# A change to a kernel

A Trainium2 kernel in raw Bass. Each change is traced through the code before it is run; then its result is given, and at the end why.

## The inputs

From the reference program:

~~~python
kernel_name = 'mk_flamingo_gated_d2_seqx_r2_f53e9f'
~~~

The reference program's inputs, by name, type and shape:

~~~text
x: float32 [8, 512, 512]
ctx_1024: float32 [8, 120, 512]
mask_BxS2_ik0: int32 [8, 120]
g_xattn: float32 [2]
g_ffn: float32 [2]
L0_xattn_W_q: float32 [512, 512]
L0_xattn_W_k: float32 [512, 512]
L0_xattn_W_v: float32 [512, 512]
L0_xattn_W_o: float32 [512, 512]
L0_ffn_Wc: float32 [512, 32, 4]
L0_ffn_bc: float32 [32, 4]
L0_ffn_W1: float32 [32, 4, 512, 32]
L0_ffn_b1: float32 [32, 4, 32]
L0_ffn_W2: float32 [32, 4, 512, 32]
L0_ffn_b2: float32 [32, 4, 512]
L1_xattn_Wq: float32 [512, 512]
L1_xattn_bq: float32 [512]
L1_xattn_Wk: float32 [512, 512]
L1_xattn_bk: float32 [512]
L1_xattn_Wv: float32 [512, 512]
L1_xattn_bv: float32 [512]
L1_xattn_Wo: float32 [512, 512]
L1_xattn_bo: float32 [512]
L1_ffn_W_r: float32 [512, 512]
L1_ffn_W_k: float32 [512, 512]
L1_ffn_W_v: float32 [512, 512]
L1_ffn_mu_r: float32 [512]
L1_ffn_mu_k: float32 [512]
~~~

## The kernel

This version passes the check below. Parts that the changes do not touch are left out, as marked.

~~~python
from collections import namedtuple
from contextlib import ExitStack
import concourse.bass as bass
import numpy as np
from concourse import mybir
ALU = mybir.AluOpType
ACT = mybir.ActivationFunctionType
AX = mybir.AxisListType
F32 = mybir.dt.float32
F32R = mybir.dt.float32r
I32 = mybir.dt.int32
P = 128
B, T, D = 8, 512, 512
S2 = 120
H, DK = 16, 32
C = D // P
NT = T // P
HJ = P // DK
ES, EF, G = 128, 32, 32
NG = B * T // G
GB = T // G
GT = P // G
NTILE = B * NT
# ... lines 24 to 30 left out
def f(ap):
    return ap.bitcast(F32)
EARLY_BYTES = 56800
KB = 1024
# ... lines 35 to 45 left out
FFN_ROOMS = [("a1_wqh", (0, 16 * KB), "f_wh0 f_wl0"), ("a1_pr", (0, 16 * KB), "f_wh1 f_wl1"),
             ("a1_rp", (0, 32 * KB), "f_x4"), ("a1_xn", (0, 8 * KB), "f_mix"), ("a1_permb", (0, 8 * KB), "f_xn"),
             ("a1_x", (2 * X_SPAN, 8 * KB), "f_dif"), ("a1_x", (X_SPAN, 8 * KB), "f_xmkh"),
             ("a1_xth", (-32, 16 * KB + 32), "f_xt f_xmkl"), ("a1_qh", (0, 8 * KB), "f_xmrh"),
             ("a1_ql", (0, 8 * KB), "f_xmrl"), ("a1_bc", (0, 16 * KB), "f_wh2 f_wl2"),
             ("a1_woh", (0, 16 * KB), "f_kh f_kl"), ("a1_ath", (0, 8 * KB), "f_th"), ("a1_atl", (0, 8 * KB), "f_ka f_kk"),
             ("a1_pvs", (0, 4 * KB), "f_tmp"), ("e_b1", (0, 400), "f_mu f_gate f_stats f_mv f_mark f_ve f_rstd")]
# ... lines 53 to 61 stand in the diff
Prepared = namedtuple("Prepared", "load_x load_weight load_constants high_parts low_parts tanh_gate power first_token "
                                  "mixes_low transposed mixes_high norm_first mixes_first transposes banks_back")
class Place:
    def __init__(self, nc, start, end):
        self.nc, self.here, self.end, self.at = nc, start, end, {}
    def __call__(self, name, shape, dt=F32):
        at = -(-self.here // 32) * 32
        self.here = at + 4 * int(np.prod(shape[1:]))
        assert self.here <= self.end, (name, self.here - self.end)
        self.at[name] = at
        return self.nc.alloc_sbuf_tensor_at(name, shape, dt, offset=at)
    def over(self, name, shape, other, dt=F32):
        return self.nc.alloc_sbuf_tensor_at(name, shape, dt, offset=self.at[other])
class Steps:
    def __init__(self, eng, sem, base=0):
        self.eng, self.sem, self.base, self.n = eng, sem, base, 0
    def count(self, ins):
        ins.then_inc(self.sem, 1)
        self.n += 1
    def link(self, ins):
        self.count(ins)
        self.eng.wait_ge(self.sem, self.base + self.n)
class Semaphores:
    def __init__(self, nc):
        self.nc, self.held = nc, []
    def __call__(self, name):
        self.held.append(self.nc.alloc_semaphore(name=name))
# ... lines 89 to 97 left out
def three_passes(pe, out, lhs, rhs, ready=None):
# ... lines 99 to 105 left out
    return last
def keys_and_values(nc, sb, sem, bank, ctx_t, weights, biases, mask, mask_t, x, kh_d, kl_d, v_d, norms_d, following):
    N = B * S2
    HALF = N // 2
# ... lines 110 to 125 stand in the diff
    full = [sem(f"kv_full{i}") for i in range(NB)]
    ctx_in, bias_in = [sem(f"kv_ctx_in{c}") for c in range(C)], sem("kv_bias_in")
    w_in = [sem(f"kv_w_in{i}") for i in range(4)]
# ... lines 129 to 156 stand in the diff
        def load_x(j):
            sp.dma_start(xb[:, j % NX], x[j].rearrange("(t p) d -> p t d", p=P)).then_inc(x_in[j % NX], 16)
        def store_norm(j):
            sp.wait_ge(rstd_done, j + 1)
            sp.dma_start(norms_d[j], norms[:, j]).then_inc(norm_st[min(j, 2)], 16)
        def store_k(lay, u):
            n, m, half = 8 * lay + u, u // 2, u % 2
            rows, cols = slice(m * P, (m + 1) * P), slice(half * HALF, (half + 1) * HALF)
            sp.wait_ge(k_lo, n + 1)
            sp.dma_start(kh_d[lay][rows, cols], f(kh[:, n % NK, :])).then_inc(k_st[n % NK], 16)
            sp.dma_start(kl_d[lay][rows, cols], f(kl[:, n % NK, :])).then_inc(k_st[n % NK], 16)
        def store_v(lay, u):
            n = 8 * lay + u
            sp.wait_ge(v_done, n + 1)
            sp.dma_start(v_d[lay][u * S2:(u + 1) * S2, :], vo[:, n % NV, :]).then_inc(v_st[n % NV], 16)
        load_w(0)
        for c in range(C):
# ... lines 174 to 185 stand in the diff
                    sp.wait_ge(full[b], 2)
# ... lines 187 to 219 stand in the diff
            sp.wait_ge(v_st[i], 16 * 16 // NV)
        sp.wait_ge(norm_st[2], 16 * (B - 2))
    def gpsimd(pool):
        steps = Steps(pool, pchain)
# ... lines 224 to 246 stand in the diff
        def high_parts(i):
# ... lines 248 to 307 stand in the diff
            dve.drain().then_inc(held_done, 1)
# ... lines 309 to 327 stand in the diff
            steps.count(dve.memset(mark[:, :], 0.0))
            for t in range(NT):
                ins = dve.bn_stats(stats[:, t, :], xb[:, j % NX, t, :])
            steps.link(ins)
            steps.count(dve.memset(mark[:, :], 0.0))
            for t in range(NT):
                ins = dve.bn_aggr(mv[:, t, :], stats[:, t, :])
            steps.link(ins)
            if j:
                dve.wait_ge(rstd_done, j)
            dve.tensor_scalar(norms[:, j, 0, :], mv[:, :, 0], 1.0, None, ALU.mult)
            dve.tensor_scalar(ve[:, :], mv[:, :, 1], EPS, None, ALU.add).then_inc(ve_done, 1)
# ... lines 340 to 401 stand in the diff
        self.nc, self.rooms, self.places = nc, rooms, {}
        self.before = {name: at for place in before for name, at in place.at.items()}
    @property
    def at(self):
        return {name: at for place in self.places.values() for name, at in place.at.items()}
    def __call__(self, name, shape, dt=F32):
        for of, (skip, size), names in self.rooms:
# ... lines 409 to 413 left out
    def over(self, name, shape, other, dt=F32):
        return self.nc.alloc_sbuf_tensor_at(name, shape, dt, offset=self.at[other])
class Uses:
    def __init__(self, before, turn, last, after=(), first=None):
        self.before, self.turn, self.last, self.after = before, turn, last, after
# ... lines 419 to 428 left out
            return at
        if known and i == B:
            return at + len(self.first) + len(self.turn) * (B - 2) + len(self.last)
        return i * len(self.turn) + (at + len(self.first) - len(self.turn))
# ... lines 433 to 443 stand in the diff
                 ["score"] * 3 + ["bc"])
# ... lines 445 to 451 stand in the diff
    TW = (("t", TB), ("w", W))
    MT = (("m", M), ("t", TB))
    FOUR = (*TW, ("v", V), ("m", M))
    n_ = lambda s: f"a{lay}_{s}"
    shapes = dict(
        wqh=([P, C, D], F32R), wql=([P, C, D], F32R), woh=([P, C, D], F32R), wol=([P, C, D], F32R),
        kl=([P, C, S2], F32R), mpick=([P, C, S2], F32R), kbd=([P, C, HJ * S2], F32R), vals=([S2, D + 1], F32),
        pick=([S2, C, C, DK], F32), bc=([P, C, C, P], F32R), mx=([P, NT, HJ, DK], F32), ident=([P, P], F32),
        mhalf=([P, NT], F32), gate=([P, 2], F32), part=([P, 1], F32), stats=([P, NT, 6], F32), mv=([P, NT, 2], F32),
# ... lines 461 to 480 left out
    wqh, wql, woh, wol, kl, mpick, kbd, v, pick, bc, mx, ident, mhalf, gate, part, stats, mv, mark, ve, rstd, qh, ql, \
        xth, xtl, pr, ath, atl, pvs, mt, rs, rx, xn, xs = (tile[n] for n in (
# ... lines 483 to 488 left out
    if route:
        xr, mr, wch, wcl, bcol, tie, lg, gmax, perm, chosen = (tile[n] for n in (
# ... lines 491 to 499 left out
    bank = dict(zip(names, eight))
    full, free = {k: sem(n_("full_" + k)) for k in names}, {k: sem(n_("free_" + k)) for k in names}
    x_in, x_st = sem(n_("x_in")), sem(n_("x_st"))
    k_in, kbd_in, v_in = sem(n_("k_in")), sem(n_("kbd_in")), sem(n_("v_in"))
    w_in = [sem(n_(f"w_in{i}")) for i in range(3)]
    c_in = sem(n_("c_in"))
    w_hi, w_lo = [sem(n_(f"w_hi{i}")) for i in range(2)], [sem(n_(f"w_lo{i}")) for i in range(2)]
    const = sem(n_("const"))
    e_hi, e_lo, gated = sem(n_("e_hi")), sem(n_("e_lo")), sem(n_("gated"))
    ve_done, rstd_done = sem(n_("ve_done")), sem(n_("rstd_done"))
    xt_hi, q_hi, a_hi, a_lo = (sem(n_(s)) for s in ("xt_hi", "q_hi", "a_hi", "a_lo"))
    dchain, fchain = sem(n_("dchain")), sem(n_("fchain"))
# ... lines 512 to 522 left out
    prior = lambda i: None if first_turn(i) else i - 1
# ... lines 524 to 533 left out
    def load_x(sp, j):
        sp.dma_start(xs[:, place_of(j)], tokens(io["x"][j])).then_inc(x_in, 16)
# ... lines 536 to 539 left out
        cols = bass.ds(j * S2, S2)
        src = io["kh"].rearrange("(c j p) s -> j p c s", p=DK, j=HJ)
# ... lines 542 to 548 left out
        of = 0 if isinstance(j, int) and j < HALF else 1
        src = io["rp"][of].rearrange("u (c j a t) s d -> (u c) s j t a d", c=2, a=GT, t=NT)
# ... lines 551 to 556 left out
    def load_output_weight(sp):
        sp.dma_start(raw_o[:, :, :], rows(io["wo"])).then_inc(w_in[1], 16)
# ... lines 559 to 577 left out
        steps = Steps(pool, fchain, CONST_STEPS[n][0] if n in CONST_STEPS else 0)
# ... lines 579 to 619 left out
    def spread_tables(pool):
        steps = Steps(pool, fchain, CONST_STEPS[0][1] - 1)
# ... lines 622 to 629 left out
        for q in range(C):
            for d in range(2):
                steps.link(pool.affine_select(out=spread[:, :, q], in_=spread[:, :, q], compare_op=ALU.not_equal,
                                              fill=1.0, base=-8 * q - d, pattern=[[-2, C], [-DK, HJ], [0, DK]],
# ... lines 634 to 654 left out
    def low_parts(eng, i):
        hi, lo, raw = ((wqh, wql, raw_q), (woh, wol, raw_o))[i]
        for c in range(C):
            eng.wait_ge(w_hi[i], c + 1)
            eng.tensor_tensor(lo[:, c], raw[:, c], f(hi[:, c]), ALU.subtract).then_inc(w_lo[i], 1)
    def first_norm(pool, j, cs):
        by_token = mr[:, :].rearrange("q (p a t) -> q a t p", a=2, t=NT)
        mean, rstd_ = by_token[:, 0], by_token[:, 1]
        of = lambda c: xr[:, c].rearrange("q (t p) -> q t p", p=P)
        for c in cs:
            pool.wait_ge(xr_in, 32 * (j + 1))
            pool.tensor_tensor(of(c), of(c), mean, ALU.subtract).then_inc(centred, 1)
        for c in cs:
            pool.wait_ge(centred, C * j + c + 1)
            pool.tensor_tensor(of(c), of(c), rstd_, ALU.mult).then_inc(scaled, 1)
    def first_norm_high(act, j, cs=range(C)):
        for c in cs:
            act.wait_ge(scaled, C * j + c + 1)
            act.activation(xth[:, c], xr[:, c], ACT.Copy).then_inc(xt_hi, 1)
    def first_norm_low(dve, j, cs=range(C)):
        for c in cs:
# ... lines 676 to 682 stand in the diff
    def turned(i, c):
        if i is not None:
            return f"s{c}", S.n(i, "ln1", 0)
        return FOUR[c][0], FOUR[c][1].n(None, "ln1", 0)
    def load_behind(sp, u):
        if u == 6:
            sp.wait_ge(front.cleared, 1)
        if u == 7:
# ... lines 691 to 694 left out
            sp.dma_start(bq[:, :], io["bq"]).then_inc(c_in, 16)
# ... lines 696 to 814 left out
        def power(count):
            pool.wait_ge(ve_done, count + 1)
            pool.tensor_tensor(rstd[:, :], ve[:, :], mhalf[:, :], ALU.pow).then_inc(rstd_done, 1)
# ... lines 818 to 864 left out
    def scalar(act, step_of=None):
# ... lines 866 to 870 left out
        def second_norm(i, cs):
            for c in cs:
                k, uses = TW[c % 2]
                act.wait_ge(full[k], uses.n(i, "ln2", c // 2) + 1)
                act.activation(ath[:, c], bank[k][:, :], ACT.Copy).then_inc(yt_hi, 1)
        def queries(i, ms):
            for m in ms:
                k, uses = WV[m % 2]
                act.wait_ge(full[k], uses.n(i, "q", m // 2) + 1)
                act.activation(qh[:, m], bank[k][:, :], ACT.Identity,
                               bias=bq[:, m:m + 1] if merge else 0.0).then_inc(q_hi, 1)
        def negated_max(i):
            act.wait_ge(full["t"], TB.n(i, "mt", 0) + 1)
            act.activation(mt[:, :], bank["t"][:, :], ACT.Copy, scale=-1.0).then_inc(free["t"], 1)
        def choices_out(i):
            last = isinstance(i, int) and i == B
            act.wait_ge(full["t"], TB.n(i, "chosen", 0) + 1)
            if not last and not (isinstance(i, int) and i == 1):
# ... lines 889 to 898 stand in the diff
            def exp(h):
                g, k = h // HJ, f"s{h % HJ}"
                act.wait_ge(full[k], (S.n(i, "score", g - 1) if g else S.n(prior(i), "score", -1)) + 1)
# ... lines 902 to 905 left out
            def values(g):
                act.wait_ge(full["v"], V.n(i, "pv", g) + 1)
                act.activation(pvs[:, g], bank["v"][:, :], ACT.Copy).then_inc(free["v"], 1)
# ... lines 909 to 966 left out
        def behind(act, p):
            if p == 20:
                act.wait_ge(front.cleared, 1)
            if p == 22:
                act.wait_ge(w_in[2], 16)
                act.activation(b2h[:, :], b2[:, :], ACT.Copy).then_inc(e_hi, 1)
                act.wait_ge(c_in, 16 * 3)
                act.activation(gate[:, :], gate[:, :], ACT.Tanh).then_inc(gated, 1)
            if p == MERGE_AT:
                query_weights_high(act)
            if p == NORM_AT:
                turned_high(None, range(C))
            if p in QUERIES_AT:
                queries(None, (QUERIES_AT.index(p),))
            if p == ROWS_AT:
                negated_max(None)
# ... lines 983 to 998 left out
    def vector(dve, step_of=None):
        steps = Steps(dve, dchain)
# ... lines 1001 to 1012 left out
        def apply(x, count, to=xn):
# ... lines 1014 to 1035 left out
        def second_norm(i, cs):
            for c in cs:
                k = TW[c % 2][0]
                dve.wait_ge(yt_hi, C * (i - 1) + c + 1)
                dve.tensor_tensor(atl[:, c], bank[k][:, :], f(ath[:, c]), ALU.subtract).then_inc(free[k], 1)
        def queries(j, ms):
            for m in ms:
                k = WV[m % 2][0]
                dve.wait_ge(q_hi, C * j + m + 1)
                src, dst = bank[k][:, :], ql[:, m]
                if merge:
                    ins = dve.scalar_tensor_tensor(out=dst, in0=src, scalar=bq[:, m:m + 1], in1=f(qh[:, m]),
                                                   op0=ALU.add, op1=ALU.subtract)
# ... lines 1049 to 1072 stand in the diff
            if p == 26:
                steps = Steps(dve, dchain)
                dve.wait_ge(const, 1)
                steps.link(dve.tensor_reduce(part[:, :], ident[:, :].rearrange("p (a b) -> p b a", b=2)[:, 1, :], AX.X,
# ... lines 1077 to 1079 left out
                dve.tensor_tensor(b2l[:, :], b2[:, :], f(b2h[:, :]), ALU.subtract).then_inc(e_lo, 1)
                dve.wait_ge(gated, 1)
# ... lines 1082 to 1191 left out
    def tensor(pe, banks_read=None, step_of=None):
# ... lines 1193 to 1221 left out
        def queries(i, m):
            k, uses = WV[m % 2]
            pe.wait_ge(free[k], uses.n(i, "q", m // 2))
            cols = slice(m * P, (m + 1) * P)
            three_passes(pe, bank[k][:, :], lambda c: (wqh[:, c, cols], wql[:, c, cols]),
                         lambda c: (xth[:, c, :], xtl[:, c, :]),
                         first_ready(i) if m == 0 else None).then_inc(full[k], 1)
        def max_tile(i, j, r, t):
            k, use = max_bank(i, r, t)
            pe.wait_ge(free[k], use)
            if t == 0:
                pe.wait_ge(q_hi, C * j + r + 1)
            pe.matmul(bank[k][:, 0:HJ * S2], qh[:, r, t * P:(t + 1) * P], kbd[:, r, :], start=True, stop=True)\
              .then_inc(full[k], 1)
        def max_rows(i):
            for t in range(NT):
                k, use = max_bank(i, C - 1, t)
                pe.wait_ge(free[k], use + 1)
            pe.wait_ge(free["t"], TB.n(i, "mt", 0))
            for t in range(NT):
                last = pe.transpose(bank["t"][:, t * P:(t + 1) * P], mx[:, t].rearrange("p a m -> p (a m)"),
                                    ident[:, :])
            last.then_inc(full["t"], 1)
# ... lines 1245 to 1261 left out
        def merge_tile(i, j, t):
# ... lines 1263 to 1266 left out
            out, cols = bank[k], slice(t * P, (t + 1) * P)
# ... lines 1268 to 1275 left out
        def behind(pe, p):
# ... lines 1277 to 1285 left out
            if p in QUERIES_AT:
                m = QUERIES_AT.index(p)
                if m == 0:
                    pe.wait_ge(w_lo[0], C)
                queries(None, m)
            if p in MAXIMA_AT:
                r = MAXIMA_AT.index(p)
                if r == 0:
                    pe.wait_ge(kbd_in, 16 * HJ)
                for t in range(NT):
                    max_tile(None, 0, r, t)
            if p == ROWS_AT:
                max_rows(None)
            if p == 2 * EK - 1:
# ... lines 1300 to 1320 stand in the diff
            three_passes(pe, bank["t"][:, :], lambda c: (wch[:, c, :], wcl[:, c, :]),
                         lambda c: (ath[:, c, :], atl[:, c, :]), second_ready(i)).then_inc(full["t"], 1)
        def choices(i):
            pe.wait_ge(permed, i)
            pe.wait_ge(free["t"], TB.n(i, "chosen", 0))
# ... lines 1326 to 1328 left out
        def turn(i):
# ... lines 1330 to 1410 left out
            for t in range(NT):
                k, uses = WV[t % 2]
                pe.wait_ge(free[k], uses.n(i, "o", t // 2))
                out, cols = bank[k][:, :], slice(t * P, (t + 1) * P)
# ... lines 1415 to 1430 left out
        if route:
# ... lines 1432 to 1446 left out
            pe.wait_ge(free["t"], TB.n(B, "chosen", 0) + 1)
            after[0].gather(pe, 0, 7)
    def banks_free(pe):
        for k, uses in WV:
            pe.wait_ge(free[k], uses.n(B - 1, "o", 1) + 1)
    if merge:
        return Engines(sync, gpsimd, scalar, vector, tensor), banks_free, ident, mhalf, \
# ... lines 1454 to 1460 stand in the diff
    WG, WE = EK // 4, 4 * EJ
    SETS, TS = NTILE // 4, 4
    RB, RO, KS, RW = 6, 4, 8, 4
# ... lines 1464 to 1469 left out
    chosen = sb["weights"]("e_chosen", [P, NTILE, ES])
    flat = gt[0][:, :, :].rearrange("p e n -> p (e n)")
    ring = [x[:, :, :].rearrange("p n d -> p (n d)").rearrange("p (q e d) -> p q e d", e=EJ, d=D) for x in (chosen, xc[1])]
# ... lines 1473 to 1506 left out
        sp.dma_start(chosen[:, tiles], io["chosen"][:, tiles]).then_inc(chosen_in[q], 16)
# ... lines 1508 to 1709 left out
def feed_forward(nc, tile, sem, eight, ident, mhalf, io):
# ... lines 1711 to 1719 left out
    wh, wl = ([tile(f"f_{n}{i}", [P, C, D], F32R) for i in range(3)] for n in ("wh", "wl"))
    raws = [tile.over(f"f_raw{i}", [P, C, D], f"f_wl{i}") for i in range(3)]
    mu, gate = tile("f_mu", [P, 2, C]), tile("f_gate", [P, 1])
# ... lines 1723 to 1726 left out
    ve, rstd = tile("f_ve", [P, NT]), tile("f_rstd", [P, NT])
# ... lines 1728 to 1731 left out
    kh, kl = tile("f_kh", [P, C, T], F32R), tile("f_kl", [P, C, T], F32R)
    th, tmp = tile("f_th", [P, NT, D]), tile("f_tmp", [P, 2, D])
    bank = {k: eight[i] for k, i in BANK.items()}
    full, free = {k: sem(k + "_full") for k in BANK}, {k: sem(k + "_free") for k in BANK}
    w_in, c_in, x_in, x_st = [sem(f"f_w_in{i}") for i in range(3)], sem("f_c_in"), sem("f_x_in"), sem("f_x_st")
    w_hi, w_lo = [sem(f"f_w_hi{i}") for i in range(3)], [sem(f"f_w_lo{i}") for i in range(3)]
    const, gated = sem("f_const"), sem("f_gated")
    ve_done, rstd_done, xn_done = sem("f_ve_done"), sem("f_rstd_done"), sem("f_xn_done")
    stored = sem("f_stored")
    mixed, mix_hi, mix_lo = ([sem(f"f_{n}{a}") for a in "kr"] for n in ("mixed", "mix_hi", "mix_lo"))
    squared, k_hi, k_lo = sem("f_squared"), sem("f_k_hi"), sem("f_k_lo")
    dchain, fchain, out_done = sem("f_dchain"), sem("f_fchain"), sem("f_out_done")
    def load_x(sp, j):
        sp.dma_start(x4[:, j % 4], io["x"][j].rearrange("(t p) d -> p t d", p=P)).then_inc(x_in, 16)
# ... lines 1746 to 1755 left out
    def low_parts(eng, i):
        for c in range(C):
            eng.wait_ge(w_hi[i], c + 1)
            eng.tensor_tensor(wl[i][:, c], raws[i][:, c], f(wh[i][:, c]), ALU.subtract).then_inc(w_lo[i], 1)
# ... lines 1760 to 1762 left out
    def power(pool, j):
        pool.wait_ge(ve_done, j + 1)
        pool.tensor_tensor(rstd[:, :], ve[:, :], mhalf[:, :], ALU.pow).then_inc(rstd_done, 1)
# ... lines 1766 to 1785 left out
    def norm(dve, steps, x, j):
        steps.count(dve.memset(mark[:, :], 0.0))
        for t in range(NT):
            ins = dve.bn_stats(stats[:, t, :], x[:, t, :])
        steps.link(ins)
        steps.count(dve.memset(mark[:, :], 0.0))
        for t in range(NT):
            ins = dve.bn_aggr(mv[:, t, :], stats[:, t, :])
        steps.link(ins)
        dve.tensor_scalar(ve[:, :], mv[:, :, 1], EPS, None, ALU.add).then_inc(ve_done, 1)
        dve.wait_ge(rstd_done, j + 1)
        for t in range(NT):
            dve.tensor_scalar(xn[:, t, :], x[:, t, :], mv[:, t, 0:1], rstd[:, t:t + 1], ALU.subtract, ALU.mult)\
               .then_inc(xn_done, 1)
# ... lines 1800 to 1889 left out
        steps = Steps(dve, dchain, LN_STEPS + C)
# ... lines 1891 to 1919 left out
    def tensor(pe, banks_read):
        pe.wait_ge(w_lo[0], C)
        def turn(i):
# ... lines 1923 to 1940 left out
            for t in range(NT):
                cols = slice(t * P, (t + 1) * P)
# ... lines 1943 to 1951 left out
def build(nc, a, out):
    def dram(name, shape, dt=F32):
        return nc.dram_tensor(name, shape, dt).ap()
    N = B * S2
# ... lines 1956 to 1970 left out
    with ExitStack() as ctx:
        eight = [ctx.enter_context(nc.psum_tensor(f"b{i}", [P, 512], F32)) for i in range(8)]
        sem = Semaphores(nc)
        base, split, top = nc.sbuf_base, nc.sbuf_base + EARLY_BYTES, nc.sbuf_top
        WQ = 4 * 2 * C * D
        spaces = dict(late=Place(nc, split, top), weights=Place(nc, base, split), tables=Place(nc, base + 32 + WQ, split))
        behind, later = [], []
        ex, begun, front = experts(nc, spaces, sem, eight, dict(
            chosen=chosen_d, xn=xn_d.rearrange("b (t p) d -> (b t) p d", p=P), w1=a["w1"], b1=a["b1"], w2=a["w2"],
            rp=rp_d), behind)
        mine = len(sem.held)
        l0, ahead = attention(nc, 0, first, Place(nc, base, split), Place(nc, split, top), sem, eight, [begun],
                              turned_place=Place(nc, top - 8 * KB, top - 4 * KB + 32))
        kv, banks_read = keys_and_values(nc, Place(nc, split, top), sem, eight, a["ctx_t"],
                                         [a["k0"], a["v0"], a["k1"], a["v1"]], [a["bk"], a["bv"]], a["mask"],
                                         a["mask_t"], a["x"], kh_d, kl_d, v_d, norms_d, ahead)
        numbers = sem.passed(mine, len(sem.held))
        tiles = Tiles(nc, spaces.values(), SECOND_ROOMS)
        l1, banks_free, ident, mhalf, prologue = attention(nc, 1, second, tiles, tiles, sem, eight, later, front)
        behind.append(prologue)
        last_tiles = Tiles(nc, [*spaces.values(), *tiles.places.values()], FFN_ROOMS)
        ffn, prepared = feed_forward(nc, last_tiles, sem, eight, ident, mhalf, third)
# ... lines 1993 to 2061 left out
~~~

## The check

Each version is built for the chip and then run in the instruction-level simulator with its race detector on. The run must end, and the outputs must be finite and agree with the reference within bounds. A version can fail by a data race, a semaphore race, a deadlock, NaN or inf, wrong values, a read of memory that it has not written, or a refusal by the build. The simulator fills memory that was never written with NaN and refuses most reads of bytes that still belong to an earlier tile.

## Change 1, to the kernel above

~~~diff
--- before.py
+++ after.py
@@ -53,9 +53,11 @@
 HALF = B // 2
 Engines = namedtuple("Engines", "sync gpsimd scalar vector tensor")
 LN_STEPS = 4
+QUERIES_AFTER = {23: (0, 1), 24: (2,), 26: (3,)}
+MAXIMA_AFTER = {n: ((n - 24) // 2, (0, 1) if n % 2 == 0 else (2, 3)) for n in range(24, 32)}
 MERGE_AT, NORM_AT, QUERIES_AT, MAXIMA_AT, ROWS_AT = 39, 40, (42, 44, 47, 51), (45, 49, 53, 55), 57
 Ahead = namedtuple("Ahead", "load_weights load_first load_keys load_second load_output_weight constants first_norm query_weights_high first_norm_high "
-                            "first_norm_low")
+                            "first_norm_low begin_act begin_dve begin_pe")
 Begun = namedtuple("Begun", "load_ahead gather evict_act evict_dve on_act chosen")
 Behind = namedtuple("Behind", "load act dve pe")
 Front = namedtuple("Front", "cleared half_written written groups_read spare_banks banks")
@@ -110,16 +112,14 @@
     NB, NK, NV, NX = 4, 3, 4, 2
     w_hl = [(sb(f"kv_wh{i}", [P, C, D], F32R), sb(f"kv_wl{i}", [P, C, D], F32R)) for i in range(3)]
     wh, wl = [a for a, _ in w_hl], [a for _, a in w_hl]
-    ch, cl = sb("kv_ch", [P, C, N], F32R), sb("kv_cl", [P, C, N], F32R)
-    raw, craw = [sb.over(f"kv_raw{i}", [P, C, D], f"kv_wl{i}") for i in range(3)], sb.over("kv_craw", [P, C, N], "kv_cl")
+    raw = [sb.over(f"kv_raw{i}", [P, C, D], f"kv_wl{i}") for i in range(3)]
+    ch, cl, craw = sb("kv_ch", [P, C, N], F32R), sb("kv_cl", [P, C, N], F32R), sb("kv_craw", [P, C, N])
     mask_i, held, dropped = sb("kv_mask_i", [P, N], I32), sb("kv_held", [P, N]), sb("kv_dropped", [P, N])
-    kraw, kept = sb("kv_kraw", [P, NK, HALF]), sb("kv_kept", [P, NK, HALF])
-    fill = sb.over("kv_fill", [P, HALF], "kv_mask_i")
     kh, kl = sb("kv_kh", [P, NK, HALF], F32R), sb("kv_kl", [P, NK, HALF], F32R)
     vo, bvm = sb("kv_vo", [S2, NV, D + 1]), sb("kv_bvm", [S2, 2, D])
     bk, bv = sb("kv_bk", [P, C]), sb("kv_bv", [S2, D])
     mcol_i, vm = sb("kv_mcol_i", [S2, B], I32), sb("kv_vm", [S2, B])
-    share, empty, mean = sb("kv_share", [P, B]), sb("kv_empty", [P, B]), sb("kv_mean", [P, 2, B // 2])
+    share, empty, mean = sb("kv_share", [P, B]), sb("kv_empty", [P, B]), sb("kv_mean", [P, C, B])
     stats, mv, mark = sb("kv_stats", [P, NT, 6]), sb("kv_mv", [P, NT, 2]), sb("kv_mark", [P, 1])
     ve, mhalf, norms = sb("kv_ve", [P, NT]), sb("kv_mhalf", [P, NT]), sb("kv_norms", [P, B, 2, NT])
     xb = sb("kv_xb", [P, NX, NT, D])
@@ -129,28 +129,17 @@
     hi_done, lo_done = sem("kv_hi_done"), sem("kv_lo_done")
     k_hi, k_lo, v_done = sem("kv_k_hi"), sem("kv_k_lo"), sem("kv_v_done")
     k_st, v_st = [sem(f"kv_k_st{i}") for i in range(NK)], [sem(f"kv_v_st{i}") for i in range(NV)]
-    mask_in, held_done, vm_done = sem("kv_mask_in"), sem("kv_held_done"), sem("kv_vm_done")
-    k_raw, kept_done, k_new, bvm_done = sem("kv_k_raw"), sem("kv_kept_done"), sem("kv_k_new"), sem("kv_bvm_done")
+    mask_in, held_done, vm_done, bvm_done = sem("kv_mask_in"), sem("kv_held_done"), sem("kv_vm_done"), sem("kv_bvm_done")
+    kept, filled, new_hi, new_lo = (sem("kv_" + s) for s in ("kept", "filled", "new_hi", "new_lo"))
     x_in, norm_st = [sem(f"kv_x_in{i}") for i in range(NX)], [sem(f"kv_norm_st{i}") for i in range(3)]
     const, ve_done, rstd_done = (sem("kv_" + s) for s in ("const", "ve_done", "rstd_done"))
     chain, pchain = sem("kv_chain"), sem("kv_pchain")
-    units = [(0, "k", u) for u in range(8)] + [(0, "v", u) for u in range(8)] + [(1, "k", 0), (1, "k", 1)]
-    for u in range(2, 8):
-        units += [(1, "k", u), (1, "v", u - 2)]
-    units += [(1, "v", 6), (1, "v", 7)]
-    assert sorted(units) == [(lay, kind, u) for lay in range(2) for kind in "kv" for u in range(8)]
-    SLOT = (0, 1, 2, 0)
-    SPLITS = {3: 1, 9: 2, 14: 3}
-    MASKS, LAST_K = 12, len(units) - 4
-    NORMED, NORMED_HIGH, NORMED_LOW = {12: (0, 1), 14: (2, 3)}, {18: (0, 1), 20: (2, 3)}, {19: (0, 1), 21: (2, 3)}
-    def norm_after(n):
-        return n // 3 if n % 3 == 1 and n // 3 < B else None
-    def stored_after(n):
-        return n // 3 - 1 if n % 3 == 0 and 0 < n // 3 <= B else None
-    def new_key(kind, u):
-        return u - 2 if kind == "k" and u >= 2 else u + 1 if kind == "v" and u >= 5 and u <= 6 else None
-    def stand_in(kind, u):
-        return u - 1 if kind == "k" and u else 7 if kind == "v" and u == 5 else None
+    units = [(lay, kind, u) for lay, kind in ((0, "k"), (0, "v"), (1, "v"), (1, "k")) for u in range(8)]
+    SLOT, TURN_OF = (0, 1, 2, 0), (0, 2, 4, 3)
+    SPLITS, MASKS = {3: 1, 11: 3, 19: 2}, 6
+    KEPT, MEANS, FILLS, RENEW = {9: 0, 10: 1, 12: 2, 13: 3}, {11: 0, 12: 1, 14: 2, 15: 3}, {16: 0, 17: 1, 18: 2, 19: 3}, 23
+    NORMED, NORMED_HIGH, NORMED_LOW = {15: (0, 1), 17: (2, 3)}, {18: (0, 1), 20: (2, 3)}, {20: (0, 1), 21: (2, 3)}
+    QUERY_WEIGHT = 17
     def sync(sp):
         def load_w(i):
             sp.dma_start(raw[SLOT[i]][:, :, :], weights[i].rearrange("(c p) n -> p c n", p=P)).then_inc(w_in[i], 16)
@@ -174,12 +163,12 @@
             sp.dma_start(craw[:, c], ctx_t.rearrange("(c p) n -> p c n", p=P)[:, c]).then_inc(ctx_in[c], 16)
         load_w(1)
         load_x(0)
+        sp.dma_start(mask_i[:, :], mask.rearrange("b s -> (b s)").partition_broadcast(P)).then_inc(mask_in, 16)
+        sp.dma_start(mcol_i[:, :], mask_t).then_inc(mask_in, 16)
         load_x(1)
-        load_w(2)
         sp.dma_start(bk[:, :], biases[0]).then_inc(bias_in, 16)
         sp.dma_start(bv[:, :], biases[1].partition_broadcast(S2)).then_inc(bias_in, 16)
-        sp.dma_start(mask_i[:, :], mask.rearrange("b s -> (b s)").partition_broadcast(P)).then_inc(mask_in, 16)
-        sp.dma_start(mcol_i[:, :], mask_t).then_inc(mask_in, 16)
+        load_w(2)
         for n, (lay, kind, u) in enumerate(units):
             if n == 8:
                 for b in range(NB):
@@ -187,33 +176,29 @@
                 load_w(3)
             if kind == "v":
                 store_v(lay, u)
-            elif not lay:
+            else:
                 store_k(lay, u)
-            if lay and new_key(kind, u) is not None:
-                store_k(lay, new_key(kind, u))
-            j = stored_after(n)
-            if j is not None:
-                store_norm(j)
-            elif n % 3 == 2 and n // 3 + NX < B:
-                j = n // 3 + NX
-                sp.wait_ge(ve_done, j - NX + 1)
-                load_x(j)
+            if n and n % 4 == 0:
+                store_norm(n // 4 - 1)
+            if n % 4 == 2 and n // 4 + NX < B:
+                sp.wait_ge(ve_done, n // 4 + 1)
+                load_x(n // 4 + NX)
             if n == 9:
                 sp.wait_ge(norm_st[0], 16)
                 following.load_first(sp)
             if n == 12:
                 following.load_weights(sp)
-            if n == 18:
+            if n == 17:
                 for b in range(NK):
                     sp.wait_ge(k_st[b], 32 * len(range(b, 8, NK)))
                 sp.wait_ge(v_st[0], 16)
                 following.load_keys(sp)
-            if n == 22:
+            if n == 23:
                 sp.wait_ge(norm_st[1], 16)
                 following.load_second(sp)
-            if n == LAST_K + 1:
-                sp.wait_ge(full[LAST_K % NB], LAST_K // NB + 1)
-                following.load_output_weight(sp)
+        store_norm(B - 1)
+        sp.wait_ge(full[(len(units) - 1) % NB], len(units) // NB)
+        following.load_output_weight(sp)
         for i in range(NK):
             sp.wait_ge(k_st[i], 32 * len(range(i, 16, NK)))
         for i in range(NV):
@@ -224,23 +209,17 @@
         pool.memset(mhalf[:, :], -0.5)
         steps.link(pool.memset(vo[:, :, D:D + 1], 1.0))
         pool.drain().then_inc(const, 1)
-        def power(j):
-            pool.wait_ge(ve_done, j + 1)
-            pool.tensor_tensor(norms[:, j, 1, :], ve[:, :], mhalf[:, :], ALU.pow).then_inc(rstd_done, 1)
-        for n, (lay, kind, u) in enumerate(units):
-            if lay and kind == "k":
-                half, k = u % 2, u % NK
+        for n in range(len(units)):
+            following.constants(pool, n)
+            if n in KEPT:
+                c = KEPT[n]
                 pool.wait_ge(held_done, 1)
-                pool.wait_ge(k_raw, u + 1)
-                if u >= NK:
-                    pool.wait_ge(k_hi, 8 + u - NK + 1)
-                    pool.wait_ge(k_lo, 8 + u - NK + 1)
-                pool.tensor_tensor(kept[:, k], kraw[:, k], held[:, half * HALF:(half + 1) * HALF],
-                                   ALU.mult).then_inc(kept_done, 1)
-            j = norm_after(n)
-            if j is not None:
-                power(j)
-            following.constants(pool, n)
+                pool.wait_ge(lo_done, C + c + 1)
+                pool.tensor_tensor(craw[:, c], craw[:, c], held[:, :], ALU.mult).then_inc(kept, 1)
+            if n % 4 == 1:
+                j = n // 4
+                pool.wait_ge(ve_done, j + 1)
+                pool.tensor_tensor(norms[:, j, 1, :], ve[:, :], mhalf[:, :], ALU.pow).then_inc(rstd_done, 1)
             if n in NORMED:
                 following.first_norm(pool, 0, NORMED[n])
     def scalar(act):
@@ -248,60 +227,54 @@
             act.wait_ge(w_in[i], 16)
             for c in range(C):
                 act.activation(wh[SLOT[i]][:, c], raw[SLOT[i]][:, c], ACT.Copy).then_inc(hi_done, 1)
-        def new_high(u):
-            n = 8 + u
-            act.wait_ge(k_new, u + 1)
-            act.wait_ge(k_st[n % NK], 32 * (n // NK))
-            act.activation(kh[:, n % NK, :], kept[:, u % NK], ACT.Copy).then_inc(k_hi, 1)
         high_parts(0)
         for c in range(C):
             act.wait_ge(ctx_in[c], 16)
             act.activation(ch[:, c], craw[:, c], ACT.Copy).then_inc(hi_done, 1)
         for n, (lay, kind, u) in enumerate(units):
+            k = (8 * lay + u) % (NK if kind == "k" else NV)
             if n in SPLITS:
                 high_parts(SPLITS[n])
-            if n == 17:
+            if n == QUERY_WEIGHT:
                 following.query_weights_high(act)
-            if kind == "k" and not lay:
-                act.wait_ge(full[n % NB], n // NB + 1)
-                if u >= NK:
-                    act.wait_ge(k_st[u % NK], 32 * (u // NK))
-                act.activation(kh[:, u % NK, :], bank[n % NB][:, 0:HALF], ACT.Copy).then_inc(k_hi, 1)
-            elif kind == "k":
+            if kind == "v" and lay:
+                act.wait_ge(vm_done, 1)
                 act.wait_ge(bias_in, 32)
-                act.wait_ge(full[n % NB], n // NB + 1)
-                if u >= NK:
-                    act.wait_ge(kept_done, u - NK + 1)
-                act.activation(kraw[:, u % NK, :], bank[n % NB][:, 0:HALF], ACT.Identity,
-                               bias=bk[:, u // 2:u // 2 + 1]).then_inc(k_raw, 1)
-            elif not lay:
-                k = u % NV
-                act.wait_ge(full[n % NB], n // NB + 1)
-                if u >= NV:
-                    act.wait_ge(v_st[k], 16 * (u // NV))
-                act.wait_ge(const, 1)
-                act.activation(vo[:, k, 0:D], bank[n % NB][0:S2, :], ACT.Copy).then_inc(v_done, 1)
-            else:
-                act.wait_ge(vm_done, 1)
                 if u >= 2:
                     act.wait_ge(v_done, 8 + u - 1)
                 act.activation(bvm[:, u % 2, :], bv[:, :], ACT.Copy, scale=vm[:, u:u + 1]).then_inc(bvm_done, 1)
-            if lay and new_key(kind, u) is not None:
-                new_high(new_key(kind, u))
+            else:
+                act.wait_ge(full[n % NB], n // NB + 1)
+                if kind == "v":
+                    if u >= NV:
+                        act.wait_ge(v_st[k], 16 * (u // NV))
+                    act.wait_ge(const, 1)
+                    act.activation(vo[:, k, 0:D], bank[n % NB][0:S2, :], ACT.Copy).then_inc(v_done, 1)
+                else:
+                    if lay or u >= NK:
+                        act.wait_ge(k_st[k], 32 * ((8 * lay + u) // NK))
+                    act.activation(kh[:, k, :], bank[n % NB][:, 0:HALF], ACT.Identity,
+                                   bias=bk[:, u // 2:u // 2 + 1] if lay else 0.0).then_inc(k_hi, 1)
             if n in NORMED_HIGH:
                 following.first_norm_high(act, 0, NORMED_HIGH[n])
+            if n == RENEW:
+                act.wait_ge(full[n % NB], n // NB + 1)
+                for c in range(C):
+                    act.wait_ge(filled, c + 1)
+                    act.activation(ch[:, c], craw[:, c], ACT.Copy).then_inc(new_hi, 1)
+            following.begin_act(act, n)
     def vector(dve):
         steps = Steps(dve, chain)
-        by_batch = lambda a: a.rearrange("p (b s) -> p b s", s=S2)
-        def low_parts(hi, lo, whole, before):
+        of_batch = lambda b: slice(b * S2, (b + 1) * S2)
+        def low_parts(hi, lo, whole, count):
             for c in range(C):
-                dve.wait_ge(hi_done, before + c + 1)
+                dve.wait_ge(hi_done, count + c + 1)
                 dve.tensor_tensor(lo[:, c], whole[:, c], f(hi[:, c]), ALU.subtract).then_inc(lo_done, 1)
         def mask_tables():
             dve.wait_ge(mask_in, 32)
             dve.tensor_scalar(dropped[:, :], mask_i[:, :], 0.0, None, ALU.is_equal)
             steps.link(dve.tensor_scalar(held[:, :], mask_i[:, :], 0.0, None, ALU.not_equal))
-            steps.link(dve.tensor_reduce(share[:, :], by_batch(held[:, :]), AX.X, ALU.add))
+            steps.link(dve.tensor_reduce(share[:, :], held[:, :].rearrange("p (b s) -> p b s", s=S2), AX.X, ALU.add))
             dve.tensor_scalar(empty[:, :], share[:, :], 0.0, None, ALU.is_equal)
             steps.link(dve.tensor_scalar(share[:, :], share[:, :], 1.0, None, ALU.max))
             steps.link(dve.reciprocal(share[:, :], share[:, :]))
@@ -309,19 +282,6 @@
             steps.link(dve.tensor_scalar(vm[:, :], mcol_i[:, :], 0.0, None, ALU.not_equal))
             steps.link(dve.tensor_tensor(vm[:, :], vm[:, :], empty[0:S2, :], ALU.max))
             dve.drain().then_inc(vm_done, 1)
-        def stand_ins(u):
-            half, k = u % 2, u % NK
-            dve.wait_ge(kept_done, u + 1)
-            steps.link(dve.tensor_reduce(mean[:, u % 2], by_batch(kept[:, k]), AX.X, ALU.add))
-            steps.link(dve.tensor_tensor(mean[:, u % 2], mean[:, u % 2], share[:, half * 4:half * 4 + 4], ALU.mult))
-            steps.link(dve.tensor_tensor(by_batch(fill[:, :]), by_batch(dropped[:, half * HALF:(half + 1) * HALF]),
-                                         mean[:, u % 2].unsqueeze(2).broadcast_to([P, B // 2, S2]), ALU.mult))
-            dve.tensor_tensor(kept[:, k], kept[:, k], fill[:, :], ALU.add).then_inc(k_new, 1)
-        def new_low(u):
-            n = 8 + u
-            dve.wait_ge(k_hi, n + 1)
-            dve.wait_ge(k_st[n % NK], 32 * (n // NK))
-            dve.tensor_tensor(kl[:, n % NK, :], kept[:, u % NK], f(kh[:, n % NK, :]), ALU.subtract).then_inc(k_lo, 1)
         def norm(j):
             dve.wait_ge(x_in[j % NX], 16 * (j // NX + 1))
             dve.wait_ge(const, 1)
@@ -340,62 +300,80 @@
         low_parts(wh[0], wl[0], raw[0], 0)
         low_parts(ch, cl, craw, C)
         for n, (lay, kind, u) in enumerate(units):
+            k = (8 * lay + u) % (NK if kind == "k" else NV)
             if n in SPLITS:
                 i = SPLITS[n]
-                low_parts(wh[SLOT[i]], wl[SLOT[i]], raw[SLOT[i]], C * (i + 1))
+                low_parts(wh[SLOT[i]], wl[SLOT[i]], raw[SLOT[i]], C * TURN_OF[i])
             if n == MASKS:
                 mask_tables()
             src = bank[n % NB]
-            if kind == "k" and not lay:
-                dve.wait_ge(k_hi, u + 1)
-                if u >= NK:
-                    dve.wait_ge(k_st[u % NK], 32 * (u // NK))
-                dve.tensor_tensor(kl[:, u % NK, :], src[:, 0:HALF], f(kh[:, u % NK, :]), ALU.subtract)\
-                   .then_inc(k_lo, 1)
-            elif kind == "v" and lay:
-                k = (8 + u) % NV
+            if kind == "k":
+                dve.wait_ge(k_hi, 8 * lay + u + 1)
+                if lay or u >= NK:
+                    dve.wait_ge(k_st[k], 32 * ((8 * lay + u) // NK))
+                if lay:
+                    dve.scalar_tensor_tensor(out=kl[:, k, :], in0=src[:, 0:HALF], scalar=bk[:, u // 2:u // 2 + 1],
+                                             in1=f(kh[:, k, :]), op0=ALU.add, op1=ALU.subtract).then_inc(k_lo, 1)
+                else:
+                    dve.tensor_tensor(kl[:, k, :], src[:, 0:HALF], f(kh[:, k, :]), ALU.subtract).then_inc(k_lo, 1)
+            elif lay:
                 dve.wait_ge(full[n % NB], n // NB + 1)
                 dve.wait_ge(v_st[k], 16 * ((8 + u) // NV))
                 dve.wait_ge(bvm_done, u + 1)
                 dve.tensor_scalar(vo[:, k, D:D + 1], vm[:, u:u + 1], 1.0, None, ALU.mult)
                 dve.scalar_tensor_tensor(out=vo[:, k, 0:D], in0=src[0:S2, :], scalar=vm[:, u:u + 1],
                                          in1=bvm[:, u % 2, :], op0=ALU.mult, op1=ALU.add).then_inc(v_done, 1)
-            if lay and new_key(kind, u) is not None:
-                new_low(new_key(kind, u))
-            if lay and stand_in(kind, u) is not None:
-                stand_ins(stand_in(kind, u))
+            if n in MEANS:
+                c = MEANS[n]
+                dve.wait_ge(kept, c + 1)
+                steps.link(dve.tensor_reduce(mean[:, c], craw[:, c].rearrange("p (b s) -> p b s", s=S2), AX.X, ALU.add))
+                steps.link(dve.tensor_tensor(mean[:, c], mean[:, c], share[:, :], ALU.mult))
+            if n in FILLS:
+                c = FILLS[n]
+                for b in range(B):
+                    ins = dve.scalar_tensor_tensor(out=craw[:, c, of_batch(b)], in0=dropped[:, of_batch(b)],
+                                                   scalar=mean[:, c, b:b + 1], in1=craw[:, c, of_batch(b)],
+                                                   op0=ALU.mult, op1=ALU.add)
+                ins.then_inc(filled, 1)
             if n in NORMED_LOW:
                 following.first_norm_low(dve, 0, NORMED_LOW[n])
-            j = norm_after(n)
-            if j is not None:
-                norm(j)
+            if n % 4 == 1:
+                norm(n // 4)
+            if n == RENEW:
+                for c in range(C):
+                    dve.wait_ge(new_hi, c + 1)
+                    dve.tensor_tensor(cl[:, c], craw[:, c], f(ch[:, c]), ALU.subtract).then_inc(new_lo, 1)
+            following.begin_dve(dve, n)
     def tensor(pe):
         for n, (lay, kind, u) in enumerate(units):
             i = 2 * lay + (kind == "v")
             if n:
-                pe.wait_ge(lo_done, C * (i + 2))
+                pe.wait_ge(lo_done, C * (TURN_OF[i] + 1 if i else 2))
             if n >= NB:
                 was, of, k = units[n - NB]
-                read_out = v_done if of == "v" else k_raw if was else k_lo
-                pe.wait_ge(read_out, k + 1 + (8 if of == "v" and was else 0))
+                pe.wait_ge(v_done if of == "v" else k_lo, 8 * was + k + 1)
             s = SLOT[i]
             if kind == "k":
                 m, half = u // 2, u % 2
                 cols = slice(half * HALF, (half + 1) * HALF)
+                ready = None
+                if not n:
+                    ready = lambda c: pe.wait_ge(lo_done, C + c + 1)
+                elif lay and not u:
+                    ready = lambda c: pe.wait_ge(new_lo, c + 1)
                 last = three_passes(
                     pe, bank[n % NB][:, 0:HALF],
                     lambda c: (wh[s][:, c, m * P:(m + 1) * P], wl[s][:, c, m * P:(m + 1) * P]),
-                    lambda c: (ch[:, c, cols], cl[:, c, cols]),
-                    None if n else lambda c: pe.wait_ge(lo_done, C + c + 1))
+                    lambda c: (ch[:, c, cols], cl[:, c, cols]), ready)
             else:
                 cols = slice(u * S2, (u + 1) * S2)
                 last = three_passes(pe, bank[n % NB][0:S2, :],
                                     lambda c: (ch[:, c, cols], cl[:, c, cols]),
                                     lambda c: (wh[s][:, c, :], wl[s][:, c, :]))
             last.then_inc(full[n % NB], 1)
+            following.begin_pe(pe, n)
     def banks_read(pe):
-        pe.wait_ge(v_done, 16)
-        pe.wait_ge(k_raw, 8)
+        pe.wait_ge(k_lo, 16)
     return Engines(sync, gpsimd, scalar, vector, tensor), banks_read
 class Tiles:
     def __init__(self, nc, before, rooms):
@@ -433,11 +411,11 @@
 def attention(nc, lay, io, early, late, sem, eight, after, front=None, turned_place=None):
     route, merge = lay == 0, lay == 1
     if route:
-        S = Uses(["max"] * C + ["score"], ["score"] * 3 + ["bc"] + ["max"] * C + ["score"], ["score"] * 3 + ["bc"])
+        S = Uses(["score"], ["score"] * 3 + ["bc"] + ["max"] * C + ["score"], ["score"] * 3 + ["bc"])
         V = Uses(["q"] * 2, ["pv"] * C + ["q"] * 2 + ["o"] * 2, ["pv"] * C + ["o"] * 2)
         W = Uses(["q"] * 2, ["ln2"] * 2 + ["q"] * 2 + ["o"] * 2, ["ln2"] * 2 + ["o"] * 2, ["ln2"] * 2,
                  ["q"] * 2 + ["o"] * 2)
-        TB = Uses(["mt"], ["ln2"] * 2 + ["logits", "chosen", "mt"], ["ln2"] * 2 + ["logits", "chosen"],
+        TB = Uses(["max"] * 8 + ["mt"], ["ln2"] * 2 + ["logits", "chosen", "mt"], ["ln2"] * 2 + ["logits", "chosen"],
                   ["ln2"] * 2 + ["logits", "chosen"], ["mt"])
     else:
         S = Uses(["score"], ["score"] * 3 + ["ln1", "bc"] + ["max"] * C + ["score"],
@@ -445,7 +423,7 @@
         V = Uses(["ln1"] + ["q"] * 2, ["pv"] * C + ["q"] * 2 + ["o"] * 2, ["pv"] * C + ["o"] * 2)
         W = Uses(["merge"] * 2 + ["ln1"] + ["q"] * 2, ["merge"] * 2 + ["q"] * 2 + ["o"] * 2, ["o"] * 2)
         TB = Uses(["merge"] * 2 + ["ln1"] + ["max"] * 8 + ["mt"], ["merge"] * 2 + ["mt"], [])
-    M = Uses([] if route else ["ln1"] + ["max"] * 8, ["sum"], ["sum"])
+    M = Uses(([] if route else ["ln1"]) + ["max"] * 8, ["sum"], ["sum"])
     XS = 3 if merge else 2
     TQ = T // 4
     WV = (("w", W), ("v", V))
@@ -676,7 +654,7 @@
             dve.wait_ge(xt_hi, C * j + c + 1)
             dve.tensor_tensor(xtl[:, c], xr[:, c], f(xth[:, c]), ALU.subtract).then_inc(xt_lo, 1)
     def max_bank(i, r, t):
-        if merge and i is None:
+        if i is None:
             k, uses = MT[t % 2]
             return k, uses.n(None, "max", 2 * r + t // 2)
         return f"s{t}", S.n(i, "max", r)
@@ -889,10 +867,15 @@
                 act.wait_ge(chosen_st, 16 * (i - 1))
             act.activation(after[0].chosen[:, (B - 1) * NT:B * NT] if last else chosen[:, :, :], bank["t"][:, :].rearrange("p (t e) -> p t e", t=NT), ACT.Copy)\
                .then_inc(free["t"], 1)
+        def begin(act, n):
+            if n == 22:
+                act.wait_ge(c_in, 16 * 4)
+                act.activation(gate[:, :], gate[:, :], ACT.Tanh).then_inc(gated, 1)
+            if n in QUERIES_AFTER:
+                queries(None, QUERIES_AFTER[n])
+        if route and step_of is not None:
+            return begin(act, step_of)
         if route:
-            act.wait_ge(c_in, 16 * 4)
-            act.activation(gate[:, :], gate[:, :], ACT.Tanh).then_inc(gated, 1)
-            queries(None, range(C))
             negated_max(None)
         def turn(i):
             last, tail = last_turn(i), route and not first_turn(i)
@@ -1049,24 +1032,27 @@
                 else:
                     ins = dve.tensor_tensor(dst, src, f(qh[:, m]), ALU.subtract)
                 ins.then_inc(free[k], 1)
-        def maxima(i, r):
-            for t in range(NT):
+        def maxima(i, r, ts=range(NT)):
+            for t in ts:
                 k, use = max_bank(i, r, t)
                 dve.wait_ge(full[k], use + 1)
                 dve.tensor_reduce(mx[:, t, :, r], bank[k][:, 0:HJ * S2].rearrange("p (a s) -> p a s", a=HJ),
                                   AX.X, ALU.max).then_inc(free[k], 1)
-        if route:
-            dve.wait_ge(const, 1)
-            steps.link(dve.tensor_reduce(part[:, :], ident[:, :].rearrange("p (a b) -> p b a", b=2)[:, 1, :], AX.X,
-                                         ALU.add))
-            steps.link(dve.tensor_scalar(part[:, :], part[:, :], -1.0, None, ALU.mult))
-            dve.wait_ge(c_in, 16 * 4)
-            dve.wait_ge(gated, 1)
-            queries(0, (0, 1))
-            for r in range(C):
-                maxima(None, r)
-                if r + 2 < C:
-                    queries(0, (r + 2,))
+        def begin(dve, n):
+            if n == 22:
+                steps = Steps(dve, dchain)
+                dve.wait_ge(const, 1)
+                steps.link(dve.tensor_reduce(part[:, :], ident[:, :].rearrange("p (a b) -> p b a", b=2)[:, 1, :], AX.X,
+                                             ALU.add))
+                steps.link(dve.tensor_scalar(part[:, :], part[:, :], -1.0, None, ALU.mult))
+                dve.wait_ge(c_in, 16 * 4)
+                dve.wait_ge(gated, 1)
+            if n in MAXIMA_AFTER:
+                maxima(None, *MAXIMA_AFTER[n])
+            if n in QUERIES_AFTER:
+                queries(0, QUERIES_AFTER[n])
+        if route and step_of is not None:
+            return begin(dve, step_of)
         def behind(dve, p):
             if p == 20:
                 dve.wait_ge(front.cleared, 1)
@@ -1300,21 +1286,23 @@
                 pe.wait_ge(const, 4)
                 front.banks(pe)
                 scores(None, 0, 0)
+        def begin(pe, n):
+            if n == 23:
+                pe.wait_ge(w_lo[0], C)
+            if n in MAXIMA_AFTER:
+                if n == 24:
+                    pe.wait_ge(kbd_in, 16 * HJ)
+                r, ts = MAXIMA_AFTER[n]
+                for t in ts:
+                    max_tile(None, 0, r, t)
+            for m in QUERIES_AFTER.get(n, ()):
+                queries(None, m)
         if step_of is not None:
-            return behind(pe, step_of)
+            return begin(pe, step_of) if route else behind(pe, step_of)
         if route:
-            pe.wait_ge(w_lo[0], C)
-            for m in range(2):
-                queries(None, m)
             pe.wait_ge(const, 4)
-            pe.wait_ge(kbd_in, 16 * HJ)
+            max_rows(None)
             banks_read(pe)
-            for r in range(C):
-                for t in range(NT):
-                    max_tile(None, 0, r, t)
-                if r + 2 < C:
-                    queries(None, r + 2)
-            max_rows(None)
             scores(None, 0, 0)
         def logits(i):
             pe.wait_ge(free["t"], TB.n(i, "logits", 0))
@@ -1454,7 +1442,8 @@
             Behind(load_behind, lambda act, k: scalar(act, k), lambda dve, k: vector(dve, k),
                    lambda pe, k: tensor(pe, None, k))
     ahead = Ahead(load_weights, load_first, load_first_keys, load_second, load_output_weight, constants, first_norm, query_weights_high,
-                  first_norm_high, first_norm_low)
+                  first_norm_high, first_norm_low,
+                  lambda act, n: scalar(act, n), lambda dve, n: vector(dve, n), lambda pe, n: tensor(pe, None, n))
     return Engines(sync, gpsimd, scalar, vector, tensor), ahead
 def experts(nc, sb, sem, eight, io, behind):
     XQ = NTILE // 4
~~~

### Trace

1. The hunks in order.
 - Constants: `QUERIES_AFTER` and `MAXIMA_AFTER`, plus three new `Ahead` fields.
 - Buffers: `kv_craw` gets its own bytes; `kv_kraw`, `kv_kept` and `kv_fill` go; `kv_mean` grows.
 - Semaphores `kept`, `filled`, `new_hi`, `new_lo` replace `k_raw`, `kept_done`, `k_new`; `units` is reordered and the tables renumbered.
 - sync: loads and stores retimed.
 - gpsimd: masks `craw`.
 - scalar: rebuilds `ch`.
 - vector: takes means, fills, rebuilds `cl`.
 - tensor: new waits; `banks_read` waits on `k_lo`.
 - `attention`: `S`, `TB` and `M` use lists and `max_bank`; `begin` on ACT, DVE and PE.

2. Weight order. `units` gives k0, v0, v1, k1, so i runs 0, 1, 3, 2. ACT's `hi_done` goes to 4 for weight 0, 8 for the context, 12 for weight 1 (n=3), 16 for weight 3 (n=11), 20 for weight 2 (n=19). DVE uses `C * TURN_OF[i]`: 8, 12, 16 as the base for i = 1, 3, 2. PE waits `C * (TURN_OF[i] + 1)`: 12, 16, 20. These agree. Weight 3 goes to slot 0, whose `raw` lies over `wl0`; sync waits `full` 2 on all four banks before `load_w(3)`, so units 0-7 are done. Closed.

3. Bank reuse. PE waits for unit n-4: `v_done if of == "v" else k_lo`, count `8 * was + k + 1`. For n=24 the earlier unit is (1,v,4): `v_done` 13. For n=31 it is (1,k,3): `k_lo` 12. ACT reads the same bank before `k_hi`, and DVE waits `k_hi` before `k_lo`, so one wait covers both readers. Closed.

4. Does the masking overtake a reader of `craw`? Pool waits `lo_done` C+c+1, the point at which DVE has used raw context chunk c, and ACT's read came before that through `hi_done`. DVE then waits `kept` c+1, reduces, and links. The fill reads `mean[:, c, b:b+1]` after that link; `dropped` is behind the drain in `mask_tables` at n=6. The last of eight instructions carries `filled`; ACT then copies `craw` to `ch` after unit 23 is full, which is the last reader of the old `ch` and `cl`. `new_hi` and `new_lo` order the rest, and PE waits `new_lo` c+1 at unit 24. Averaging contexts and then projecting with the bias is linear, so an all-held or partly held batch gives the same key mean. Closed.

5. Could the early queries lock? At n=23 PE issues queries 0 and 1 after unit 23, before unit 24. ACT finishes the `new_hi` loop first, which needs `filled`, from n=19 at latest; then takes queries. DVE finishes `new_lo`, then `ql`, freeing `w` and `v`. PE n=24 waits `q_hi` 1 and `kbd_in`, issued by sync at n=17. Maxima precede query 2 on PE and on DVE alike. `max_bank` gives counts 0 to 7 on `t` and `m`, which match `["max"] * 8`. No cycle in the printed lines.

6. Space, in bytes per partition with B=8, N=960, HALF=480. Weights: 6 × 8192 = 49152. `ch`, `cl`, `craw`: 3 × 15360 = 46080, running 95232. Masks: 3 × 3840, running 106752. `kh`, `kl`: 2 × 5760, running 118272. `vo` 8208, padded 8224: 126496. `bvm` 4096: 130592. `bk` padded 32 and `bv` 2048: 132672. `mcol_i`, `vm`, `share`, `empty`: 128, running 132800. `mean` 128: 132928. `stats` 96, `mv` 32, `mark` 32, `ve` 32, `mhalf` 32, `norms` 256: 133408. `xb` 16384: 149792. The old total drops `craw` 15360 and 96 of `mean`, and adds `kraw` and `kept` 11520: 145856.

7. The place starts at `split`, 56800 past base, so the new end is base + 206592 and the old one base + 202656. The Trainium skill's SBUF page gives about 208 KiB usable on trn2, 212992. `Place`'s assertion therefore holds with about 6400 to spare, and the build does not refuse.

8. Is anything else live near the top? `attention(nc, 0, ...)` gets `turned_place=Place(nc, top - 8 * KB, top - 4 * KB + 32)`, 4128 bytes, starting at about base + 204800. The old `xb` ended 2144 below it. The new `xb` ends at base + 206592, about 1792 bytes inside. That tail is slot 1, token tile 3.

9. What sits in that place? Its allocation lines are left out. The printed access `mr[:, :].rearrange("q (p a t) -> q a t p", a=2, t=NT)` gives 128 × 2 × 4 fp32 = 4096 bytes, which fits 4128 with alignment slack; it is the norm table in turned layout. `first_norm` waits `xr_in` 32, two DMAs, and `load_first` follows `norm_st[0]`, so `mr` is very probably loaded there at n=9.

10. Does a wait keep `xb` slot 1 away from that load? `load_x(3)` is issued at n=6 into slot 1. At n=8 sync waits `rstd_done` 2, which only ends with j=1. At n=9 it waits `norm_st[0]` 16, batch 0's store. Nothing on sync waits `x_in[1]` for j=3. DVE reads j=3 at n=13, and Pool reads `mr` at n=15 and 17, with j=5 loaded at n=14. The DMA page of the Trainium skill states that DMAs on one queue are not ordered with each other in completion. The j=3 write, the `mr` write, DVE's `bn_stats` and the j=5 write thus meet unordered on those bytes.

11. Does the suspicion hang on the top? It would vanish only with base-to-top at least 214784, against 212992 by the skill's figure. The exact values of `sbuf_base` and `sbuf_top` are not printed, a doubt that stays.

12. Of the remaining new writes, `qh`, `ql`, `mx` are written during units 23-31; their places are left out. Slots 0 and 1 of the weights are dead after unit 23, so a place there would be safe. `banks_read` waits `k_lo` 16, after all bank readers; s banks follow it. No further fault printed.

13. Forecast. The waits, counts and orders close. The risk is the growth of 3936 bytes, which pushes `xb` about 1792 bytes into the place kept at the top. The first meeting is a load of `xb` slot 1 against the load of the norm table, with no order between them: a data race, ahead of any wrong value it would cause.

Verdict before the run: it fails with a data race (chance of passing: 35 in 100).

### Result

The version failed with a data race.

~~~text
RaceCondition: Single-core race (core 0)
WRITE(a0_mr_99) without proper synchronization with prior op WRITE(kv_xb_135) that updates kv_x_in1 to 32, but this WRITE only waited on kv_x_in1 >= 16. Both are SDMA packets (numbered per (queue, engine) ring, over the whole run, in the order their producers registered them): prior is packets on HWDGE queue of SP (qSPDynamicHW) engines 0,1,2,3,4,5,6,7,8,9,10,11,12,13,14,15 (#29 on engine 0); current is packets on HWDGE queue of SP (qSPDynamicHW) engines 0,1,2,3,4,5,6,7,8,9,10,11,12,13,14,15 (#37 on engine 0): same ring (engine 0), but no packet from #29 up to (not including) #37 carries DMB o [cut]
Prior Instruction I-254 :  SP DMACopy wait:S[kv_ve_done]>=2 out=[dt.float32@kv_xb_135_set+2048:[[4096, 128], [512, 4], [1, 512]]] in=[dt.float32@in_x_set+786432:[[512, 128], [65536, 4], [1, 512]]] queue=qSPDynamicHW mode=Copy oob_is_err=True cce_op=AluOpType.bypass single_packet=False ant_dge_precooked=True  update:S[kv_x_in1]+=16
Current Instruction I-272 :  SP DMACopy out=[dt.float32@a0_mr_99_set:[[1024, 128], [1, 1024]]] in=[dt.float32@s_norms_set:[[0, 128], [1, 1024]]] queue=qSPDynamicHW mode=Copy oob_is_err=True cce_op=AluOpType.bypass single_packet=False ant_dge_precooked=True  update:S[a0_xr_in]+=16
~~~

## Trying a fix

Steps 8 to 10 found this. `kv_x_in1` reaching 32 is the `load_x(3)` write of `kv_xb` slot 1; the `a0_mr` write waited only on 16. Ordering that pair would leave `load_x(5)` overwriting `mr`. `xb` can end lower: `held` can replace the dead `mask_i` bytes.

~~~diff
--- before.py
+++ after.py
@@ -115,5 +115,6 @@
     raw = [sb.over(f"kv_raw{i}", [P, C, D], f"kv_wl{i}") for i in range(3)]
     ch, cl, craw = sb("kv_ch", [P, C, N], F32R), sb("kv_cl", [P, C, N], F32R), sb("kv_craw", [P, C, N])
-    mask_i, held, dropped = sb("kv_mask_i", [P, N], I32), sb("kv_held", [P, N]), sb("kv_dropped", [P, N])
+    mask_i, dropped = sb("kv_mask_i", [P, N], I32), sb("kv_dropped", [P, N])
+    held = sb.over("kv_held", [P, N], "kv_mask_i")
     kh, kl = sb("kv_kh", [P, NK, HALF], F32R), sb("kv_kl", [P, NK, HALF], F32R)
     vo, bvm = sb("kv_vo", [S2, NV, D + 1]), sb("kv_bvm", [S2, 2, D])
~~~

`xb` moves down 3840 bytes and ends at base + 202752, only 96 above its old end and likely below the place of `mr`. `mask_tables` computes `dropped` before `held` replaces `mask_i` element for element, as `wl` replaces `raw`; the existing link and drain publish it. The exact base and top are not printed. The larger doubt is a hidden fault: `qh`, `ql`, `mx`, `gate` and `part` are now written earlier, at places left out. Chance of passing: 70 in 100.

The patched version passed the check.

The check finds no race and no wrong value once `held` lies over `mask_i`; the patched version was not run on a chip. This cures the fault: `kv_xb` and the norm table no longer share bytes, and no wait is added. The change's schedule is kept. What goes is `mask_i` as separate storage after `held` is made. Where `qh`, `ql`, `mx`, `gate` and `part` lie was left out, and the forecast said so.

## Why change 1 failed

The rule is in the message and on the DMA page of the Trainium skill: one ring by itself does not order two writes; a wait on the first write's full semaphore count does. Before the change the old end of `kv_xb` stayed below the carved place, so no such wait was needed.

On the chip values would be at risk as well: batch 3's tokens, read at n=13, and the table, read at n=15, need the same bytes.

The trace in hindsight. The forecast was right, by the real cause. Steps 8 to 10 decided it: the overlap, then the missing wait for j=3 on `x_in[1]`. The last sentence of step 10 says too much, though. The j=3 write, DVE's `bn_stats` of batch 3 and the j=5 write are ordered among themselves: `norm(3)` waits `x_in[1]` 32, and `load_x(5)` waits `ve_done` 4. Only the `mr` write is unordered with each of them.

Step 9 rested on left-out lines ("very probably loaded there at n=9"); the message's write of `a0_mr`, raising `a0_xr_in`, confirms the table and its load. Step 11's doubt about the top is settled as far as needed: the message shows that the two overlap, and the pass shows that 3840 bytes less are enough. Step 12 left the places of `qh`, `ql` and `mx` open; the patched version leaves those accesses as they were and passes in the simulator.

To carry over. When a buffer grows in a place that fills towards a region carved out of its top, add up the end of the last buffer and compare it with that region's start, since the place's own assertion tests only its end. Where they overlap, look for semaphore waits that order the two loads and the reads of each: the same DMA ring gives no order between two writes. Where later loads reuse the buffer, one wait does not do: part the bytes or order every use.
